# A change to a kernel

A Trainium2 kernel in raw Bass. Each change is traced through the code before it is run; then its result is given, and at the end why.

## The inputs

From the reference program:

~~~python
kernel_name = 'mk_cond_seq_d4_seqx_r4_e9a80c'
~~~

The reference program's inputs, by name, type and shape:

~~~text
x: float32 [4, 512, 288]
cond_1152: float32 [4, 288]
L0_cond_w_adaln: float32 [288, 1728]
L0_cond_b_adaln: float32 [1728]
L0_cond_w_qkv: float32 [288, 864]
L0_cond_b_qkv: float32 [864]
L0_cond_w_proj: float32 [288, 288]
L0_cond_b_proj: float32 [288]
L0_cond_w_gate: float32 [288, 4]
L0_cond_w1: float32 [4, 288, 1152]
L0_cond_b1: float32 [4, 1152]
L0_cond_w2: float32 [4, 1152, 288]
L0_cond_b2: float32 [4, 288]
L1_cond_W_qkv: float32 [288, 864]
L1_cond_b_qkv: float32 [864]
L1_cond_W_proj: float32 [288, 288]
L1_cond_b_proj: float32 [288]
L1_cond_W_fc1: float32 [288, 1152]
L1_cond_b_fc1: float32 [1152]
L1_cond_W_fc2: float32 [1152, 288]
L1_cond_b_fc2: float32 [288]
L1_cond_W_ada: float32 [288, 1728]
L1_cond_b_ada: float32 [1728]
L2_cond_P: float32 [288, 64]
L2_cond_W: float32 [2016, 288]
L2_cond_b: float32 [2016]
L3_cond_ln1_w: float32 [288]
L3_cond_ln1_b: float32 [288]
L3_cond_wq: float32 [288, 288]
L3_cond_wk: float32 [288, 288]
L3_cond_wv: float32 [288, 288]
L3_cond_wo: float32 [288, 288]
L3_cond_wo_b: float32 [288]
L3_cond_ln2_w: float32 [288]
L3_cond_ln2_b: float32 [288]
L3_cond_fc1_w: float32 [288, 1152]
L3_cond_fc1_b: float32 [1152]
L3_cond_fc2_w: float32 [1152, 288]
L3_cond_fc2_b: float32 [288]
L3_cond_ada_w: float32 [288, 1728]
L3_cond_ada_b: float32 [1728]
~~~

## The kernel

This version passes the check below. Parts that the changes do not touch are left out, as marked.

~~~python
from contextlib import ExitStack
import numpy as np
import concourse.bass as bass
from concourse import mybir
ALU = mybir.AluOpType
ACT = mybir.ActivationFunctionType
AX = mybir.AxisListType
F32 = mybir.dt.float32
F32R = mybir.dt.float32r
I32 = mybir.dt.int32
B, N, C = 4, 512, 288
NH = 16
HD = C // NH
HID = 4 * C
NE = 4
RD = 64
P = 128
# ... lines 18 to 24 stand in the diff
NU = TT * HG
SCALE = float(HD) ** -0.5
# ... lines 27 to 29 left out
NL = 3
MOD = 6 * C
COL_LN = 8
COL_FC = COL_LN + 4 * KC
NCOL = COL_FC + NE * NJ
# ... lines 35 to 75 left out
def banks_of_other_work():
    table = {}
    n = 0
    for g in range(NG):
        for kt in range(TT):
            for place in "ABC":
                for kind, arg in other_work(g, kt, place, True, True, True):
                    if kind[:2] in ("LN", "to"):
                        continue
                    table[kind, (g + arg) % NG if kind in ("Pq", "Pk", "R", "on", "ob") else arg] = 5 + n % 3
# ... lines 86 to 91 stand in the diff
def kernel_body(nc, a, out):
    modd = nc.dram_tensor("mod_rows", [NL, B, MOD], F32).ap()
    qkd = nc.dram_tensor("qk_rows", [2, HG, HD, 4, N], F32).ap()
    vd = nc.dram_tensor("skew_rows", [B, RD * RD], F32).ap()
    with ExitStack() as ctx:
        base = [nc.sbuf_base + 31 & ~31]
        def put(name, shape, dt, at):
            size = 4 * int(np.prod(shape[1:]))
            assert at + size <= nc.sbuf_usable_end, (name, at + size)
            return nc.alloc_sbuf_tensor_at(name, shape, dt, offset=at), at + (size + 31 & ~31)
        def keep(name, shape, dt=F32):
            t, base[0] = put(name, shape, dt, base[0])
# ... lines 104 to 122 stand in the diff
        qk = keep("qk", [GR, 2, 4, N], F32R)
        vaug = keep("vaug", [P, TT, NH, 32])
# ... lines 125 to 129 left out
        selden = keep("selden", [P, HG])
        tmpx = keep("tmpx", [P, C])
        nmT = keep("nmT", [2 * HG, 2, N], F32R)
        cw = keep("cw", [P, B * TT, NE])
# ... lines 134 to 136 left out
        U = keep("U", [CW, KC, RD])
# ... lines 138 to 145 left out
        region = base[0]
        qs, at = put("qs", [P, NH, N], F32R, region)
# ... lines 148 to 170 stand in the diff
        eye8, at = put("eye8", [RD, 2, B, RD], F32, at)
        assert at <= nc.sbuf_usable_end
# ... lines 173 to 186 stand in the diff
        block = ctx.enter_context(nc.Block())
        @block.sync
# ... lines 189 to 195 stand in the diff
            def load_wf(k):
                src = a["w_skew"][:, k * 1024:(k + 1) * 1024]
                sp.dma_start(wf[0:CW, k % 2, 0:2, :], src[0:2 * CW].rearrange("(c p) n -> p c n", p=CW)).then_inc(S[f"ld_wf{k % 2}"], 16)
                sp.dma_start(wf[:, k % 2, 2, :], src[2 * CW:C + 1]).then_inc(S[f"ld_wf{k % 2}"], 16)
            def load_ada(l):
                src = a["w_ada"][l]
                sp.dma_start(ada[0:CW, l % 2, 0:2, :], src[0:2 * CW].rearrange("(c p) n -> p c n", p=CW)).then_inc(S[f"ld_ada{l % 2}"], 16)
                sp.dma_start(ada[:, l % 2, 2, :], src[2 * CW:C + 1]).then_inc(S[f"ld_ada{l % 2}"], 16)
# ... lines 204 to 207 left out
            for k in (2, 3):
                sp.wait_ge(S["skew_mm"], 2 * (k - 1))
                load_wf(k)
            sp.wait_ge(S["mod_mm"], 4)
# ... lines 212 to 214 left out
            sp.dma_start(skew[:, :, :], vd.rearrange("b (i j) -> i b j", i=RD)).then_inc(S["ld_skew"], 16)
            for l in range(NL):
                if l == 2:
                    sp.wait_ge(S["xr_done"], TT * B)
                sp.wait_ge(S["mod_stored"], 16 * NL)
# ... lines 220 to 230 stand in the diff
                             onesr[:, :].bitcast(F32).unsqueeze(1).to_broadcast([2, NH * TT, P])).then_inc(S["ones_ld"], 16)
                def stack(G, g):
                    sp.wait_ge(S["lo_done"], G * 2 + 2)
                    sp.wait_ge(S["pv_done"], G * TT + TT)
                    sp.dma_start(qkd[g % 2].rearrange("h d a n -> (h d) a n"), qk[:, g % 2, :, :].bitcast(F32)).then_inc(S["qk_st"], 16)
                    sp.wait_ge(S["qk_st"], G * 16 + 16)
                    for to, parts in ((qs, (0, 0, 1, 1)), (ks, (2, 3, 2, 3))):
                        for row, part in enumerate(parts):
                            sp.dma_start(to[HD * row:HD * row + HD, HG * g:HG * g + HG, :].bitcast(F32),
                                         qkd[g % 2, :, :, part, :].rearrange("h d n -> d h n")).then_inc(S[f"stack_ld{g}"], 16)
# ... lines 241 to 257 left out
                sp.wait_ge(S["h2_ready"], KC * B * (l + 1))
                if l == 0:
                    sp.wait_ge(S["cw_ready"], B)
                sp.wait_ge(S["xa_done"], 16 * (l + 1))
# ... lines 262 to 275 stand in the diff
        @block.gpsimd
        def _(pool):
# ... lines 278 to 284 stand in the diff
            g.tensor_copy(U[0:RD, 0, :], ident[0:RD, 0:RD]).then_inc(S["hh_step"], 1)
            g.memset(hs[:, 1:2], -1.0).then_inc(S["hh_step"], 1)
            pool.wait_ge(S["hh_step"], HH_START)
            pool.wait_ge(S["ld_p"], 16)
# ... lines 289 to 325 left out
            with pool.Fori(0, RD) as i:
# ... lines 327 to 340 left out
                assert n[0] == HH_BWD, n
        @block.tensor
        def _(pe):
# ... lines 344 to 350 stand in the diff
                if n % 2 == 0:
                    pe.wait_ge(S[f"ld_wf{n // 2 % 2}"], 32 * (n // 4 + 1))
                if n >= 4:
                    pe.wait_ge(S["skew_out"], n - 3)
                for c in range(KC):
                    k = CW + (c == KC - 1)
# ... lines 357 to 363 stand in the diff
                if l:
                    pe.wait_ge(S["mod_cp"], 4 * l)
                for n in range(4):
# ... lines 367 to 370 left out
                    ins.then_inc(S["mod_mm"], 1)
                if l:
# ... lines 373 to 383 stand in the diff
                ins = tr(ps[0:RD, 1, b * RD:(b + 1) * RD], skew[:, b, :], ident[0:RD, 0:RD])
            ins.then_inc(S["sk_tr"], 1)
            def pair_products(to, left, right):
# ... lines 387 to 390 left out
                ins.then_inc(S["ex_mm"], 1)
            for i in range(TAYLOR - 1):
                pe.wait_ge(S["ex_ev"], i + 1)
                pair_products(2 + i % 2, sx, ey[:, i % 2])
            with pe.Fori(0, DOUBLINGS // 2) as i:
                for u in range(2):
                    wait_alone(pe, S["ex_ev"], i * 2 + (TAYLOR + u), S["pe_passed"])
                    e = ey[:, (TAYLOR - 1 + u) % 2]
                    pair_products(2 + (TAYLOR - 1 + u) % 2, e, e)
            def attention_work(l, b, prev, nxt):
# ... lines 401 to 439 left out
                def turn_layernorm(which, c, i):
                    ready, done, read = (("xn1_ready", "tr1_done", "h1_ready"), ("xn2_ready", "tr2_done", "h2_ready"))[which - 1]
# ... lines 442 to 449 stand in the diff
                    if t == 0:
# ... lines 451 to 454 left out
                def gate_logits(i, bb):
                    n = bank_free("lg", 0, "lg_cp", i + 1)
                    pe.wait_ge(S["h2_ready"], i * KC + KC)
# ... lines 458 to 546 left out
                def end():
# ... lines 548 to 554 left out
                    if l == 0:
                        gate_logits(it, b)
# ... lines 557 to 577 stand in the diff
                    ins = tr(ps[0:RD, 3, c * CW:(c + 1) * CW], U[:, c, :], ident[0:CW, 0:CW])
                ins.then_inc(S["u_tr"], 1)
                pe.wait_ge(S["u_cp"], 1)
                for b in range(B):
                    pe.wait_ge(S["evac_done"], 16 * (NE + 1) + TT)
# ... lines 583 to 585 left out
                with pe.Fori(0, B) as b:
                    pe.wait_ge(S["xc_done"], b * TT + TT)
                    for c in range(KC):
                        for t in range(TT):
                            ins = tr(ps[0:CW, c, t * P:(t + 1) * P], xn[:, t, c * CW:(c + 1) * CW], ident[:, :])
# ... lines 591 to 597 stand in the diff
                        ins = mm(ps[:, 4 + t, 0:C], zT[:, t * P:(t + 1) * P], EUt[:, bass.ds(b, 1), :].rearrange("p a n -> p (a n)"), start=True, stop=True)
                        ins.then_inc(S["r_mm"], 1)
            for l in range(NL):
                if l == 2:
                    rotation()
                pe.wait_ge(S["ld_w"], 48 * (l + 1))
# ... lines 604 to 607 left out
                attention_work(l, B - 1, True, False)[1]()
# ... lines 609 to 623 stand in the diff
            for n in range(8):
                act.wait_ge(S["skew_mm"], n + 1)
                if n >= 2:
                    act.wait_ge(S[f"skew_stored{n % 2}"], 16 * (n // 2))
                A(vsb[:, n % 2, :], ps[0:B, n % 4, :], ACT.Copy).then_inc(S["skew_out"], 1)
                act.wait_ge(S["skew_out"], n + 1)
                act.dma_start(vd[:, n * 512:(n + 1) * 512], vsb[:, n % 2, :]).then_inc(S[f"skew_stored{n % 2}"], 16)
            for l in range(NL):
                if l:
                    act.wait_ge(S["mod_stored"], 16 * l)
                    act.wait_ge(S["mod_tr"], l)
                for n in range(4):
# ... lines 636 to 641 stand in the diff
                def high_part(g, what):
# ... lines 643 to 647 left out
                    A(qk[:, g % 2, 2 * what, :], ps[0:GR, BANK[("Pq", "Pk")[what], g % NG], :], ACT.Identity,
                      bias=cols[0:GR, l, NG * what + g % NG:NG * what + g % NG + 1]).then_inc(S["hi_done"], 1)
                def maxima_out(g):
                    act.wait_ge(S["nm_tr"], G + (g + 1))
                    A(nmT[:, g % 2, :], ps[0:2 * HG, BANK["R", g % NG], :], ACT.Copy).then_inc(S["nmT_ready"], 1)
                def layernorm_out(which, c, i, bb):
                    act.wait_ge(S[f"tr{which}_done"], i * KC + (c + 1 + 2 * KC * (which == 2)))
                    if which == 1:
                        act.wait_ge(S["v_mm"], i * TT) if not (isinstance(i, int) and i == 0) else None
# ... lines 657 to 663 stand in the diff
                    act.wait_ge(S["oT_ready"], G + (g + 1))
                    A(oc[:, :], bank(4), ACT.Copy).then_inc(S["oc_done"], 1)
                def exps(g, kt, which):
                    for i in which:
                        act.wait_ge(S["st_mm"], G * NU + (NU * g + kt * HG + i + 1))
                        act.wait_ge(S["pv_done"], G * TT + (TT * g + kt + 15))
                        A(pT[:, kt % 2 * HG + i, :], bank(2 + i % 2), ACT.Exp, scale=SCALE).then_inc(S["exp_done"], 1)
                def logits_out(i):
                    act.wait_ge(S["lg_mm"], i + 1)
                    A(lgT[:, :], ps[0:NE, BANK["lg", 0], :], ACT.Copy).then_inc(S["lg_cp"], 1)
                def top2_exp(i):
                    act.wait_ge(S["tk_in"], i + 1)
                    A(tk[:, 1, :, :], tk[:, 1, :, :], ACT.Exp).then_inc(S["tk_exp"], 1)
# ... lines 677 to 702 left out
                def end():
# ... lines 704 to 706 left out
                    if l == 0:
# ... lines 708 to 720 stand in the diff
                    A(hU[:, :], ps[0:RD, 3, 0:C], ACT.Copy).then_inc(S["u_cp"], 1)
                    act.wait_ge(S["eu_mm"], 1)
                    A(EUt[:, :, :], ps[0:RD, 4:8, 0:C], ACT.Copy).then_inc(S["eu_cp"], 1)
# ... lines 724 to 730 stand in the diff
                attention_work(l, 0, False, True)[0]()
                attention_work(l, 0, False, True)[1]()
                with act.Fori(1, B - 1) as b:
# ... lines 734 to 763 stand in the diff
            vt = ps[0:RD, 1, 0:B * RD].rearrange("p (b j) -> p b j", b=B)
            V.tensor_tensor(skew[:, :, :], skew[:, :, :], vt, ALU.subtract).then_inc(S["sk_dve"], 1)
            dve.wait_ge(S["sk_dve"], 1)
            for h in range(2):
                V.tensor_scalar(sx[:, h, :, :], skew[:, :, :], (1 - 2 * h) * 2.0 ** -DOUBLINGS, None, ALU.mult).then_inc(S["sk_dve"], 1)
            dve.wait_ge(S["sk_dve"], 3)
            def flat(t):
                return t.rearrange("p h b j -> p (h b j)")
            V.scalar_tensor_tensor(out=flat(ey[:, 0]), in0=flat(sx[:, :, :, :]), scalar=1.0 / TAYLOR, in1=flat(eye8[:, :, :, :]),
                                   op0=ALU.mult, op1=ALU.add).then_inc(S["ex_ev"], 1)
            for i in range(TAYLOR - 1):
                k = TAYLOR - 1 - i
                dve.wait_ge(S["ex_mm"], i + 1)
# ... lines 777 to 780 left out
                    V.tensor_copy(flat(ey[:, (i + 1) % 2]), ps[0:RD, 2 + i % 2, :]).then_inc(S["ex_ev"], 1)
# ... lines 782 to 790 left out
            def layernorm(which, i, b, eps, parts, xn_free=None):
# ... lines 792 to 812 left out
                if "c" in parts:
                    assert k[0] == LN_STEPS, k
# ... lines 815 to 822 stand in the diff
                return gates[:, bass.ds(b, 1), :].rearrange("p a n -> p (a n)")
            def attention_work(l, b, prev, nxt):
                G, it = b * NG + B * NG * l, b + B * l
                def low_part(g, what):
                    dve.wait_ge(S["hi_done"], G * 2 + (2 * g + what + 1))
                    V.scalar_tensor_tensor(out=qk[:, g % 2, 2 * what + 1, :], in0=ps[0:GR, BANK[("Pq", "Pk")[what], g % NG], :],
                                           scalar=cols[0:GR, l, NG * what + g % NG:NG * what + g % NG + 1],
                                           in1=qk[:, g % 2, 2 * what, :].bitcast(F32), op0=ALU.add, op1=ALU.subtract).then_inc(S["lo_done"], 1)
                def maxima(g, qt, which):
                    for i in which:
                        dve.wait_ge(S["max_mm"], G * NU + (NU * g + qt * HG + i + 1))
                        V.tensor_reduce(mx[:, g % NG, qt, i:i + 1], bank(i % 2), AX.X, ALU.max).then_inc(S["mx_done"], 1)
# ... lines 835 to 843 left out
                    V.tensor_tensor(vaug[:, t, :, 0:HD], ps[:, BANK["V", t], 0:C].rearrange("p (h d) -> p h d", h=NH),
                                    rows_b[:, 0, :].rearrange("p (h d) -> p h d", h=NH), ALU.add).then_inc(S["v_ready"], 1)
# ... lines 846 to 904 left out
            def top2(b, lt_bank):
# ... lines 906 to 929 left out
                dve.wait_ge(S["tk_r"], b + 1)
# ... lines 931 to 970 stand in the diff
                    dve.wait_ge(S["xr_done"], 16)
                dve.wait_ge(S["ld_gate"], 32 * l + 16)
                dve.wait_ge(S["ld_w"], 48 * (l + 1))
                attention_work(l, 0, False, True)[0]()
                attention_work(l, 0, False, True)[1]()
                with dve.Fori(1, B - 1) as b:
                    attention_work(l, b, True, True)[1]()
# ... lines 978 to 988 stand in the diff
    x = {k: np.asarray(v) for k, v in inputs.items()}
    f = np.float32
    def split_heads(w):
# ... lines 992 to 997 stand in the diff
    proj_b = [x["L0_cond_b_proj"], x["L1_cond_b_proj"], x["L3_cond_wo_b"]]
# ... lines 999 to 1003 left out
    cols = np.zeros((P, NL, NCOL), f)
# ... lines 1005 to 1011 stand in the diff
    w_skew = np.zeros((C + 1, RD * RD), f)
    w_skew[:C, iu * RD + ju] = x["L2_cond_W"].T
    w_skew[C, iu * RD + ju] = x["L2_cond_b"]
    low = np.zeros((P, TT, NE, NE), f)
# ... lines 1016 to 1033 stand in the diff
    aps = {k: nc.dram_tensor(f"in_{k}", v.shape, mybir.dt.from_np(v.dtype), kind="ExternalInput").ap() for k, v in arrays.items()}
    out = nc.dram_tensor("out", (B, N, C), F32, kind="ExternalOutput").ap()
# ... lines 1036 to 1038 left out
~~~

## The check

Each version is built for the chip and then run in the instruction-level simulator with its race detector on. The run must end, and the outputs must be finite and agree with the reference within bounds. A version can fail by a data race, a semaphore race, a deadlock, NaN or inf, wrong values, a read of memory that it has not written, or a refusal by the build. The simulator fills memory that was never written with NaN and refuses most reads of bytes that still belong to an earlier tile.

## Change 1, to the kernel above

~~~diff
--- before.py
+++ after.py
@@ -18,7 +18,11 @@
 TT = N // P
 KC = 3
 CW = C // KC
+REP = 4
+CR = C - 2 * P
 NJ = HID // P
+NQ = 3
+NJP = NJ // NQ
 HG = 4
 NG = NH // HG
 GR = HG * HD
@@ -86,6 +90,8 @@
                     n += 1
     return table
 BANK = banks_of_other_work()
+def weights_at(j, first, last):
+    return [k for k, at, when in ((0, 6, last), (1, 0, first), (2, 4, first)) if when and j == at]
 def wait_alone(eng, sem, value, passed):
     eng.wait_ge(sem, value)
     eng.sem_inc(passed, 1)
@@ -104,19 +110,21 @@
             return t
         xres = keep("xres", [P, B * TT, C])
         gates = keep("gates", [P, B, C])
-        h2T = keep("h2T", [CW, KC, B * N])
-        wqkv = keep("wqkv", [CW, KC, 3 * C])
+        h2T = keep("h2T", [P, KC, B * N])
+        wqkv = keep("wqkv", [P, KC, 3 * C])
         wproj = keep("wproj", [P, NG, C])
         rows_b = keep("rows_b", [P, 2, C])
         cols = keep("cols", [P, NL, NCOL])
-        modcol = keep("modcol", [CW, NL, 4, KC, B])
+        modcol = keep("modcol", [P, NL, 4, KC, B])
         ident = keep("ident", [P, P])
         lowmask = keep("lowmask", [P, TT, NE, NE])
         onesr = keep("onesr", [2, P], F32R)
-        wgate = keep("wgate", [CW, KC, NE])
+        wgate = keep("wgate", [P, KC, NE])
+        masks = keep("masks", [P, 2])
         silu = keep("silu", [CW + 1, KC, B])
-        xn = keep("xn", [P, TT, C])
-        hT = keep("hT", [CW, KC, N])
+        lgT, _ = put("lgT", [NE, N], F32, base[0])
+        xn = keep("xn", [P, TT, KC * P])
+        hT = keep("hT", [P, KC, N])
         stats = keep("stats", [P, TT, 6])
         mv = keep("mv", [P, TT, 2])
         nwt = keep("nwt", [P, 4, TT])
@@ -148,23 +156,31 @@
         ks, at = put("ks", [P, NH, N], F32R, at)
         oT, at = put("oT", [P, NG, N], F32, at)
         pT, at = put("pT", [P, 2 * HG, N], F32, at)
-        lgT, at = put("lgT", [NE, N], F32, at)
         shared = at
-        acc, at = put("acc", [P, B * TT, C], F32, region)
-        w1, at = put("w1", [CW, KC, HID], F32, at)
-        w2, at = put("w2", [P, NJ, C], F32, at)
-        gT, at = put("gT", [P, NJ, N], F32, at)
-        b2b, at = put("b2b", [P, C], F32, at)
+        w1h, at = put("w1h", [P, 2, HID], F32R, region)
+        w1l, at2 = put("w1l", [P, KC, HID], F32R, at)
+        w1raw, at = put("w1raw", [P, KC, HID], F32, at)
+        w1t, at = put("w1t", [P, NJP * P], F32R, at)
+        w2h, at = put("w2h", [P, NJ, C], F32R, at)
+        w2l, at2 = put("w2l", [P, NJ, C], F32R, at)
+        w2raw, at = put("w2raw", [P, NJ, C], F32, at)
+        hh, at = put("hh", [P, KC, N], F32R, at)
+        hl, at = put("hl", [P, KC, N], F32R, at)
+        gf, at = put("gf", [P, 3, N], F32, at)
+        gh, at = put("gh", [P, 3, N], F32R, at)
+        gl, at = put("gl", [P, 3, N], F32R, at)
+        b2b, at = put("b2b", [P, 2, C], F32, at)
         tmp, at = put("tmp", [P, TT, C], F32, at)
         assert at <= shared
         zT, at = put("zT", [RD, N], F32, region)
         EUt, at = put("EUt", [RD, B, C], F32, at)
         hU, at = put("hU", [RD, C], F32, at)
-        assert at <= region + 4 * B * TT * C
+        assert at <= shared
         ada, at = put("ada", [CW + 1, 2, KC, MOD], F32, region)
         wf, at = put("wf", [CW + 1, 2, KC, 1024], F32, at)
         vsb, at = put("vsb", [B, 2, 512], F32, at)
         modsb, at = put("modsb", [B, MOD], F32, at)
+        modx, at = put("modx", [B, 6, P], F32, at)
         skew, at = put("skew", [RD, B, RD], F32, at)
         sx, at = put("sx", [RD, 2, B, RD], F32, at)
         ey, at = put("ey", [RD, 2, 2, B, RD], F32, at)
@@ -173,14 +189,15 @@
         ps = ctx.enter_context(nc.psum_tensor("ps", [P, 8, N], F32))
         def bank(i):
             return ps[:, i, :]
-        names = """ld_const ld_x ld_cond ld_wf0 ld_wf1 ld_ada0 ld_ada1 ld_skew ld_gate ld_w ld_mlp ld_p silu_done
-            skew_mm skew_out skew_stored0 skew_stored1 sk_tr sk_dve ex_mm ex_ev mod_mm mod_cp mod_stored mod_tr md_step
-            ln1_step ln2_step xn1_ready xn2_ready tr1_done tr2_done h1_ready h2_ready
+        names = """ld_const ld_x ld_cond ld_wf0 ld_wf1 ld_ada0 ld_ada1 ld_skew ld_gate ld_w ld_p silu_done
+            skew_mm skew_out skew_stored0 skew_stored1 sk_tr sk_dve ex_mm ex_ev mod_mm mod_cp mod_rep mod_stored mod_tr md_step
+            ln1_step ln2_step xn1_ready xn2_ready xc1_ready xc2_ready tr1_done tr2_done h1_ready h2_ready
             qk_mm hi_done lo_done qk_st stack_ld0 stack_ld1 stack_ld2 stack_ld3 ones_ld
             v_mm v_ready max_mm mx_done nh_done nm_ready nm_tr nmT_ready nm_ld0 nm_ld1 st_mm exp_done pv_done
             oc_done on_mm rec_done rbc_ready ob_tr oT_ready pj_mm xa_t xa_g xa_done
             lg_mm lg_cp lg_tr tk_step tk_in tk_exp tk_r cw_ready
-            fc1_mm gelu_done fc2_mm evac_done acc_done gm_done xm_done
+            ld_wp0 ld_wp1 ld_wp2 ld_b2 hi_w w1_ready w2_ready hh_done hs_done
+            fc1_mm gf_done gh_done gl_done fc2_mm evac_done gm_done xm_done
             hh_step u_tr u_cp eu_mm eu_cp xc_done xt_tr xt_cp z_mm z_cp r_mm xr_done
             out_done setup_done pool_passed dve_passed pe_passed""".split()
         S = {n: ctx.enter_context(nc.semaphore(n)) for n in names}
@@ -189,7 +206,7 @@
         def _(sp):
             for dst, src in ((ident[:, :], a["ident"]), (cols[:, :, :], a["cols"]),
                              (lowmask[:, :, :, :], a["lowmask"]),
-                             (wgate[:, :, :], a["w_gate"].rearrange("(c p) e -> p c e", p=CW)),
+                             (wgate[:, :, :], a["w_gate"].rearrange("c p e -> p c e")), (masks[:, :], a["masks"]),
                              (onesr[:, :].bitcast(F32), a["ones"]), (selden[:, :], a["selden"]), (eye8[:, :, :, :], a["eye8"])):
                 sp.dma_start(dst, src).then_inc(S["ld_const"], 16)
             sp.dma_start(silu[0:CW, :, :], a["condT"].rearrange("(c p) b -> p c b", p=CW)).then_inc(S["ld_cond"], 16)
@@ -220,11 +237,11 @@
                 if l == 0:
                     sp.wait_ge(S["setup_done"], 1)
                 else:
-                    sp.wait_ge(S["fc2_mm"], 16 * (NE + l - 1) + TT)
+                    sp.wait_ge(S["fc2_mm"], NJ * B * (NE + l - 1) + 3)
                 if l:
-                    sp.wait_ge(S["xm_done"], 16 * l)
+                    sp.wait_ge(S["xm_done"], TT * B * (NE + l - 1))
                 sp.dma_start(gates[:, :, :], modd[l, :, 2 * C:3 * C].partition_broadcast(P)).then_inc(S["ld_gate"], 16)
-                sp.dma_start(wqkv[:, :, :], a["wqkv"][l].rearrange("(c p) n -> p c n", p=CW)).then_inc(S["ld_w"], 16)
+                sp.dma_start(wqkv[:, :, :], a["wqkv"][l].rearrange("c p n -> p c n")).then_inc(S["ld_w"], 16)
                 sp.dma_start(wproj[:, :, :], a["wproj"][l].rearrange("g p n -> p g n")).then_inc(S["ld_w"], 16)
                 sp.dma_start(rows_b[:, :, :], a["rows_b"][l].partition_broadcast(P)).then_inc(S["ld_w"], 16)
                 sp.dma_start(ks[4 * HD:4 * HD + 2, :, :].rearrange("r h (t n) -> r (h t) n", n=P).bitcast(F32),
@@ -262,14 +279,18 @@
                 sp.dma_start(gates[:, :, :], modd[l, :, 5 * C:6 * C].partition_broadcast(P)).then_inc(S["ld_gate"], 16)
                 for e in range(NE if l == 0 else 1):
                     p = e if l == 0 else NE + l - 1
-                    if e:
-                        sp.wait_ge(S["fc2_mm"], 16 * p + TT)
-                        sp.wait_ge(S["evac_done"], 16 * p + TT)
-                    sp.dma_start(w1[:, :, :], a["w1"][p].rearrange("(c p) n -> p c n", p=CW)).then_inc(S["ld_mlp"], 16)
-                    sp.dma_start(w2[:, :, :], a["w2"][p].rearrange("(j p) n -> p j n", p=P)).then_inc(S["ld_mlp"], 16)
-                    sp.dma_start(b2b[:, :], a["b2"][p].partition_broadcast(P)).then_inc(S["ld_mlp"], 16)
+                    sp.wait_ge(S["evac_done"], max(0, TT * B * (p - 1)) + TT)
+                    sp.dma_start(b2b[:, p % 2, :], a["b2"][p].partition_broadcast(P)).then_inc(S["ld_b2"], 16)
+                    for k in range(NQ):
+                        if e:
+                            sp.wait_ge(S["fc1_mm"], NJ * (B * p - 1) + NJP * (k + 1))
+                            sp.wait_ge(S["fc2_mm"], NJ * (B * p - 1) + NJP * (k + 1) + 3)
+                        sp.dma_start(w1raw[:, :, NJP * P * k:NJP * P * (k + 1)],
+                                     a["w1"][p][:, :, NJP * P * k:NJP * P * (k + 1)].rearrange("c p n -> p c n")).then_inc(S[f"ld_wp{k}"], 16)
+                        sp.dma_start(w2raw[:, NJP * k:NJP * (k + 1), :],
+                                     a["w2"][p][NJP * P * k:NJP * P * (k + 1)].rearrange("(j p) n -> p j n", p=P)).then_inc(S[f"ld_wp{k}"], 16)
             with sp.Fori(0, B) as b:
-                sp.wait_ge(S["xm_done"], b * TT + (2 * TT * B + TT))
+                sp.wait_ge(S["xm_done"], b * TT + (TT * B * (NE + 1) + TT))
                 sp.dma_start(out.rearrange("b (t p) c -> p (b t) c", p=P)[:, bass.ds(b * TT, TT), :],
                              xres[:, bass.ds(b * TT, TT), :]).then_inc(S["out_done"], 16)
             sp.wait_ge(S["out_done"], 16 * B)
@@ -278,7 +299,7 @@
             g = nc.gpsimd
             RED = bass.bass_isa.ReduceOp.add
             pool.dma_start(hA[:, :, :], a["P"].rearrange("(c p) d -> p c d", p=CW)).then_inc(S["ld_p"], 16)
-            pool.wait_ge(S["ld_const"], 16 * 7)
+            pool.wait_ge(S["ld_const"], 16 * 8)
             g.memset(hs[:, :], 0.5).then_inc(S["hh_step"], 1)
             g.memset(U[:, :, :], 0.0).then_inc(S["hh_step"], 1)
             pool.wait_ge(S["hh_step"], 2)
@@ -344,7 +365,7 @@
             mm, tr = nc.tensor.matmul, nc.tensor.transpose
             pe.sem_inc(S["tr2_done"], 2 * KC)
             pe.sem_inc(S["pv_done"], 16)
-            pe.sem_inc(S["fc2_mm"], TT)
+            pe.sem_inc(S["fc2_mm"], 3)
             pe.sem_inc(S["xt_tr"], KC)
             pe.wait_ge(S["silu_done"], 2)
             for n in range(8):
@@ -357,7 +378,7 @@
                     ins = mm(ps[0:B, n % 4, :], silu[0:k, c, :], wf[0:k, (n // 2) % 2, c, (n % 2) * 512:(n % 2) * 512 + 512],
                              start=(c == 0), stop=(c == KC - 1))
                 ins.then_inc(S["skew_mm"], 1)
-            pe.wait_ge(S["ld_const"], 16 * 7)
+            pe.wait_ge(S["ld_const"], 16 * 8)
             MC = MOD // 4
             for l in range(NL):
                 pe.wait_ge(S[f"ld_ada{l % 2}"], 32 * (l // 2 + 1))
@@ -373,11 +394,12 @@
                     pe.wait_ge(S["md_step"], 18 * l)
                 else:
                     pe.wait_ge(S["skew_out"], 8)
-                pe.wait_ge(S["mod_cp"], 4 * (l + 1))
+                pe.wait_ge(S["mod_rep"], l + 1)
                 for s, sec in enumerate((0, 1, 3, 4)):
                     for c in range(KC):
                         q = (s * KC + c) * B
-                        ins = tr(ps[0:CW, 0, q:q + B], modsb[:, sec * C + c * CW:sec * C + (c + 1) * CW], ident[0:B, 0:B])
+                        ins = tr(ps[:, 0, q:q + B], modsb[:, sec * C + c * P:sec * C + c * P + P] if c < 2 else modx[:, sec, :],
+                                 ident[0:B, 0:B])
                 ins.then_inc(S["mod_tr"], 1)
             pe.wait_ge(S["ld_skew"], 16)
             for b in range(B):
@@ -442,8 +464,10 @@
                     n = bank_free(f"T{which}", c, read, i * KC + (c + 1))
                     if c == 0:
                         pe.wait_ge(S[ready], i * TT + TT)
+                    if c == KC - 1:
+                        pe.wait_ge(S[f"xc{which}_ready"], i + 1)
                     for t in range(TT):
-                        ins = tr(ps[0:CW, n, t * P:(t + 1) * P], xn[:, t, c * CW:(c + 1) * CW], ident[:, :])
+                        ins = tr(ps[:, n, t * P:(t + 1) * P], xn[:, t, c * P:(c + 1) * P], ident[:, :])
                     ins.then_inc(S[done], 1)
                 def projection(t, i):
                     n = bank_free("pj", t, "xa_t", i * TT + (t + 1))
@@ -557,21 +581,38 @@
                         turn_logits(it)
                     all_read()
                 return start, steps, end
-            def mlp(p, b):
+            def fc1(p, first, it, j):
+                if first and j % NJP == 0:
+                    pe.wait_ge(S["w1_ready"], NQ * p + j // NJP + 1)
+                pe.wait_ge(S["gh_done"], it * NJ + (j + 1))
+                o = j * P
+                for c in range(KC):
+                    if j == 0:
+                        pe.wait_ge(S["hs_done"], it * KC + (c + 1))
+                    pairs = ((w1h, hh), (w1h, hl), (w1l, hh)) if c < 2 else ((w1l, hl),)
+                    for n, (w, h) in enumerate(pairs):
+                        ins = mm(bank(j % 3), w[:, c, o:o + P], h[:, c, :], start=(c == 0 and n == 0), stop=(c == KC - 1))
+                ins.then_inc(S["fc1_mm"], 1)
+            def fc2(p, first, it, j):
+                if first and j % NJP == 0:
+                    pe.wait_ge(S["w2_ready"], NQ * p + j // NJP + 1)
+                pe.wait_ge(S["gl_done"], it * NJ + (j + 4))
+                for t in range(TT):
+                    if j == 0:
+                        pe.wait_ge(S["evac_done"], it * TT + (t + 1))
+                    for n, (g, w) in enumerate(((gh, w2h), (gh, w2l), (gl, w2h))):
+                        ins = mm(ps[:, 4 + t, 0:C], g[:, j % 3, t * P:(t + 1) * P], w[:, j, :], start=(j == 0 and n == 0),
+                                 stop=(j == NJ - 1 and n == 2))
+                ins.then_inc(S["fc2_mm"], 1)
+            def mlp(p, b, first, prev):
                 it = b + B * p
                 for j in range(NJ):
-                    if j >= 3:
-                        pe.wait_ge(S["gelu_done"], it * NJ + (j - 2))
-                    for c in range(KC):
-                        ins = mm(bank(j % 3), w1[:, c, j * P:(j + 1) * P], h2T[:, c, bass.ds(b * N, N)], start=(c == 0), stop=(c == KC - 1))
-                    ins.then_inc(S["fc1_mm"], 1)
-                pe.wait_ge(S["evac_done"], it * TT + TT)
-                for t in range(TT):
-                    for j in range(NJ):
-                        if t == 0:
-                            pe.wait_ge(S["gelu_done"], it * NJ + (j + 1))
-                        ins = mm(ps[:, 4 + t, 0:C], gT[:, j, t * P:(t + 1) * P], w2[:, j, :], start=(j == 0), stop=(j == NJ - 1))
-                    ins.then_inc(S["fc2_mm"], 1)
+                    fc1(p, first, it, j)
+                    if j == 1 and prev:
+                        fc2(p - first, False, it - 1, NJ - 1)
+                    if j >= 2:
+                        fc2(p, first, it, j - 2)
+                fc2(p, first, it, NJ - 2)
             def rotation():
                 pe.wait_ge(S["hh_step"], HH_START + RD * (HH_FWD + HH_BWD))
                 for c in range(KC):
@@ -591,7 +632,7 @@
                         ins.then_inc(S["xt_tr"], 1)
                     for c in range(KC):
                         pe.wait_ge(S["xt_cp"], b * KC + (c + 1))
-                        ins = mm(ps[0:RD, 3, :], U[:, c, :], hT[:, c, :], start=(c == 0), stop=(c == KC - 1))
+                        ins = mm(ps[0:RD, 3, :], U[:, c, :], hT[0:CW, c, :], start=(c == 0), stop=(c == KC - 1))
                     ins.then_inc(S["z_mm"], 1)
                     pe.wait_ge(S["z_cp"], b + 1)
                     for t in range(TT):
@@ -609,15 +650,16 @@
                 attention_work(l, B - 1, True, False)[2]()
                 for e in range(NE if l == 0 else 1):
                     p = e if l == 0 else NE + l - 1
-                    pe.wait_ge(S["ld_mlp"], 48 * (p + 1))
-                    pe.wait_ge(S["h2_ready"], KC * B * (l + 1))
-                    with pe.Fori(0, B) as b:
-                        mlp(p, b)
+                    mlp(p, 0, True, e > 0)
+                    with pe.Fori(1, B) as b:
+                        mlp(p, b, False, True)
+                fc2(p, False, B * p + B - 1, NJ - 1)
         @block.scalar
         def _(act):
             A = nc.scalar.activation
             act.sem_inc(S["exp_done"], 2)
             act.sem_inc(S["oc_done"], 1)
+            act.sem_inc(S["gh_done"], 3)
             act.dma_start(xres[:, :, :], a["x"].rearrange("b (t p) c -> p (b t) c", p=P)).then_inc(S["ld_x"], 16)
             act.wait_ge(S["ld_cond"], 16)
             A(silu[0:CW, :, :], silu[0:CW, :, :], ACT.Silu).then_inc(S["silu_done"], 1)
@@ -636,6 +678,8 @@
                     act.wait_ge(S["mod_mm"], 4 * l + n + 1)
                     A(modsb[:, n * (MOD // 4):(n + 1) * (MOD // 4)], ps[0:B, 4 + n, 0:MOD // 4], ACT.Copy).then_inc(S["mod_cp"], 1)
                 act.wait_ge(S["mod_cp"], 4 * l + 4)
+                A(modx[:, :, :].rearrange("b s (r c) -> b s r c", c=CR), modsb[:, :].rearrange("b (s c) -> b s c", c=C)[:, :, 2 * P:C].unsqueeze(2)
+                  .to_broadcast([B, 6, REP, CR]), ACT.Copy).then_inc(S["mod_rep"], 1)
                 act.dma_start(modd[l], modsb[:, :]).then_inc(S["mod_stored"], 16)
             def attention_work(l, b, prev, nxt):
                 G, it = b * NG + B * NG * l, b + B * l
@@ -657,7 +701,7 @@
                         dst = hT[:, c, :]
                     else:
                         dst = h2T[:, c, bass.ds(bb * N, N)]
-                    A(dst, ps[0:CW, BANK[f"T{which}", c], :], ACT.Identity, bias=modcol[:, l, 2 * which - 2, c, bass.ds(bb, 1)],
+                    A(dst, ps[:, BANK[f"T{which}", c], :], ACT.Identity, bias=modcol[:, l, 2 * which - 2, c, bass.ds(bb, 1)],
                       scale=modcol[:, l, 2 * which - 1, c, bass.ds(bb, 1)]).then_inc(S[f"h{which}_ready"], 1)
                 def sums_out(g):
                     act.wait_ge(S["pv_done"], G * TT + (TT * (g + 1) + 16))
@@ -708,13 +752,25 @@
                         logits_out(it)
                         top2_exp(it)
                 return start, steps, end
-            def mlp(l, e, p, b):
+            def weights_high(p, k):
+                act.wait_ge(S[f"ld_wp{k}"], 32 * (p + 1))
+                o = slice(NJP * P * k, NJP * P * (k + 1))
+                if NQ * p + k:
+                    act.wait_ge(S["w1_ready"], NQ * p + k)
+                A(w1h[:, :, o], w1raw[:, 0:2, o], ACT.Copy).then_inc(S["hi_w"], 1)
+                A(w1t[:, :], w1raw[:, 2, o], ACT.Copy).then_inc(S["hi_w"], 1)
+                A(w2h[:, NJP * k:NJP * (k + 1), :], w2raw[:, NJP * k:NJP * (k + 1), :], ACT.Copy).then_inc(S["hi_w"], 1)
+            def mlp(l, e, p, b, first, last):
                 it = b + B * p
-                act.wait_ge(S["fc2_mm"], it * TT + TT)
                 for j in range(NJ):
+                    for k in weights_at(j, first, last):
+                        weights_high(p + (k == 0), k)
                     act.wait_ge(S["fc1_mm"], it * NJ + (j + 1))
-                    A(gT[:, j, :], bank(j % 3), ACT.Gelu if l == 2 else ACT.Gelu_apprx_tanh,
-                      bias=cols[:, l, COL_FC + NJ * e + j:COL_FC + NJ * e + j + 1]).then_inc(S["gelu_done"], 1)
+                    act.wait_ge(S["gl_done"], it * NJ + (j + 1))
+                    act.wait_ge(S["fc2_mm"], it * NJ + (j + 1))
+                    gelu, bias = ACT.Gelu if l == 2 else ACT.Gelu_apprx_tanh, cols[:, l, COL_FC + NJ * e + j:COL_FC + NJ * e + j + 1]
+                    A(gf[:, j % 3, :], bank(j % 3), gelu, bias=bias).then_inc(S["gf_done"], 1)
+                    A(gh[:, j % 3, :], bank(j % 3), gelu, bias=bias).then_inc(S["gh_done"], 1)
             for l in range(NL):
                 if l == 2:
                     act.wait_ge(S["u_tr"], 1)
@@ -724,7 +780,7 @@
                     with act.Fori(0, B) as b:
                         for c in range(KC):
                             act.wait_ge(S["xt_tr"], b * KC + (KC + c + 1))
-                            A(hT[:, c, :], ps[0:CW, c, :], ACT.Copy).then_inc(S["xt_cp"], 1)
+                            A(hT[0:CW, c, :], ps[0:CW, c, :], ACT.Copy).then_inc(S["xt_cp"], 1)
                         act.wait_ge(S["z_mm"], b + 1)
                         A(zT[:, :], ps[0:RD, 3, :], ACT.Copy).then_inc(S["z_cp"], 1)
                 act.wait_ge(S["md_step"], 18 * (l + 1))
@@ -734,30 +790,36 @@
                     attention_work(l, b, True, True)[1]()
                 attention_work(l, B - 1, True, False)[1]()
                 attention_work(l, B - 1, True, False)[2]()
-                for e in range(NE if l == 0 else 1):
+                passes = NE if l == 0 else 1
+                for e in range(passes):
                     p = e if l == 0 else NE + l - 1
-                    with act.Fori(0, B) as b:
-                        mlp(l, e, p, b)
+                    if e == 0:
+                        weights_high(p, 0)
+                    mlp(l, e, p, 0, True, False)
+                    with act.Fori(1, B - 1) as b:
+                        mlp(l, e, p, b, False, False)
+                    mlp(l, e, p, B - 1, False, e + 1 < passes)
         @block.vector
         def _(dve):
             V = nc.vector
             dve.sem_inc(S["evac_done"], TT)
             dve.sem_inc(S["oT_ready"], 1)
+            dve.sem_inc(S["gl_done"], 3)
             V.memset(silu[CW:CW + 1, :, :], 1.0).then_inc(S["silu_done"], 1)
             V.memset(vaug[:, :, :, :], 1.0)
-            dve.wait_ge(S["ld_const"], 16 * 7)
+            dve.wait_ge(S["ld_const"], 16 * 8)
             for l in range(NL):
                 dve.wait_ge(S["mod_tr"], l + 1)
-                tp = ps[0:CW, 0, 0:4 * KC * B].rearrange("p (s c b) -> p s c b", s=4, c=KC)
+                tp = ps[:, 0, 0:4 * KC * B].rearrange("p (s c b) -> p s c b", s=4, c=KC)
                 for s in (0, 2):
                     for c in range(KC):
-                        lnw = cols[0:CW, l, COL_LN + 3 * s + c:COL_LN + 3 * s + c + 1]
-                        lnb = cols[0:CW, l, COL_LN + 3 * s + KC + c:COL_LN + 3 * s + KC + c + 1]
+                        lnw = cols[:, l, COL_LN + 3 * s + c:COL_LN + 3 * s + c + 1]
+                        lnb = cols[:, l, COL_LN + 3 * s + KC + c:COL_LN + 3 * s + KC + c + 1]
                         V.tensor_scalar(modcol[:, l, s + 1, c, :], tp[:, s + 1, c, :], 1.0, lnw, ALU.add, ALU.mult).then_inc(S["md_step"], 1)
-                        V.tensor_scalar(stats[0:CW, 0, 0:B], tp[:, s + 1, c, :], 1.0, lnb, ALU.add, ALU.mult).then_inc(S["md_step"], 1)
+                        V.tensor_scalar(stats[:, 0, 0:B], tp[:, s + 1, c, :], 1.0, lnb, ALU.add, ALU.mult).then_inc(S["md_step"], 1)
                         k = (l * 2 + s // 2) * KC + c
                         dve.wait_ge(S["md_step"], 3 * k + 2)
-                        V.tensor_tensor(modcol[:, l, s, c, :], stats[0:CW, 0, 0:B], tp[:, s, c, :], ALU.add).then_inc(S["md_step"], 1)
+                        V.tensor_tensor(modcol[:, l, s, c, :], stats[:, 0, 0:B], tp[:, s, c, :], ALU.add).then_inc(S["md_step"], 1)
                         dve.wait_ge(S["md_step"], 3 * k + 3)
             dve.wait_ge(S["ld_skew"], 16)
             dve.wait_ge(S["sk_tr"], 1)
@@ -815,8 +877,11 @@
                     if xn_free:
                         dve.wait_ge(*xn_free)
                     for t in range(TT):
-                        V.tensor_scalar(xn[:, t, :], xrow(b, t), mv[:, t, 0:1], y[:, t:t + 1],
+                        V.tensor_scalar(xn[:, t, 0:C], xrow(b, t), mv[:, t, 0:1], y[:, t:t + 1],
                                         ALU.subtract, ALU.mult).then_inc(S[f"xn{which}_ready"], 1)
+                    dve.wait_ge(S[f"xn{which}_ready"], i * TT + TT)
+                    V.tensor_copy(xn[:, :, C:KC * P].rearrange("p t (r c) -> p t r c", c=CR),
+                                  xn[:, :, 2 * P:C].unsqueeze(2).to_broadcast([P, TT, REP - 1, CR])).then_inc(S[f"xc{which}_ready"], 1)
             def xrow(b, t):
                 return xres[:, bass.ds(b * TT + t, 1), :].rearrange("p a n -> p (a n)")
             def gate_row(b):
@@ -931,40 +996,70 @@
                 V.tensor_tensor(cw[:, bass.ds(b * TT, TT), :], sel, tkm[:, 0, :].unsqueeze(2).to_broadcast([P, TT, NE]),
                                 ALU.mult).then_inc(S["cw_ready"], 1)
                 assert k[0] == 9, k
-            def mlp(l, e, p, b):
+            def split_input(i, b):
+                if not (isinstance(i, int) and i == 0):
+                    dve.wait_ge(S["fc1_mm"], i * NJ)
+                for c in range(KC):
+                    V.tensor_copy(hh[:, c, :], h2T[:, c, bass.ds(b * N, N)]).then_inc(S["hh_done"], 1)
+                for c in range(KC):
+                    dve.wait_ge(S["hh_done"], i * KC + (c + 1))
+                    src = h2T[:, c, bass.ds(b * N, N)]
+                    if c < 2:
+                        V.tensor_tensor(hl[:, c, :], src, hh[:, c, :].bitcast(F32), ALU.subtract).then_inc(S["hs_done"], 1)
+                    else:
+                        V.scalar_tensor_tensor(out=hl[:, c, :], in0=hh[:, c, :].bitcast(F32), scalar=masks[:, 0:1], in1=src,
+                                               op0=ALU.mult, op1=ALU.add).then_inc(S["hs_done"], 1)
+            def weights_low(p, k):
+                o, q = slice(NJP * P * k, NJP * P * (k + 1)), slice(NJP * k, NJP * (k + 1))
+                n = 3 * (NQ * p + k)
+                dve.wait_ge(S["hi_w"], n + 2)
+                V.tensor_tensor(w1l[:, 0:2, o], w1raw[:, 0:2, o], w1h[:, :, o].bitcast(F32), ALU.subtract)
+                V.scalar_tensor_tensor(out=w1l[:, 2, o], in0=w1t[:, :].bitcast(F32), scalar=masks[:, 1:2], in1=w1raw[:, 2, o],
+                                       op0=ALU.mult, op1=ALU.add).then_inc(S["w1_ready"], 1)
+                dve.wait_ge(S["hi_w"], n + 3)
+                V.tensor_tensor(w2l[:, q, :], w2raw[:, q, :], w2h[:, q, :].bitcast(F32), ALU.subtract).then_inc(S["w2_ready"], 1)
+            def bias_out(p, i):
+                dve.wait_ge(S["fc2_mm"], i * NJ + (NJ + 3))
+                for t in range(TT):
+                    if t == 0:
+                        dve.wait_ge(S["xm_done"], i * TT + 1) if not (isinstance(i, int) and i == 0) else None
+                    V.tensor_tensor(tmp[:, t, :], ps[:, 4 + t, 0:C], b2b[:, p % 2, :], ALU.add).then_inc(S["evac_done"], 1)
+            def add_mlp(l, e, i, b, t):
+                dve.wait_ge(S["evac_done"], i * TT + (TT + t + 1))
+                src = tmp[:, t, :]
+                if l == 0:
+                    V.scalar_tensor_tensor(out=src, in0=src, scalar=cw[:, bass.ds(b * TT + t, 1), e:e + 1].rearrange("p a n -> p (a n)"),
+                                           in1=gate_row(b), op0=ALU.mult, op1=ALU.mult).then_inc(S["gm_done"], 1)
+                else:
+                    V.tensor_tensor(src, src, gate_row(b), ALU.mult).then_inc(S["gm_done"], 1)
+                dve.wait_ge(S["gm_done"], i * TT + (t + 1))
+                V.tensor_tensor(xrow(b, t), xrow(b, t), src, ALU.add).then_inc(S["xm_done"], 1)
+            def mlp(l, e, p, b, prev, next_batch, first, last):
                 it = b + B * p
-                fin = (e == NE - 1) or l > 0
-                fi = b + B * l
-                for t in range(TT):
-                    dve.wait_ge(S["fc2_mm"], it * TT + (TT + t + 1))
-                    V.tensor_tensor(tmp[:, t, :], ps[:, 4 + t, 0:C], b2b[:, :], ALU.add).then_inc(S["evac_done"], 1)
-                    dve.wait_ge(S["evac_done"], it * TT + (TT + t + 1))
-                    src = tmp[:, t, :]
-                    if l == 0:
-                        row = acc[:, bass.ds(b * TT + t, 1), :].rearrange("p a n -> p (a n)")
-                        wgt = cw[:, bass.ds(b * TT + t, 1), e:e + 1].rearrange("p a n -> p (a n)")
-                        if e == 0:
-                            V.tensor_scalar(row, src, wgt, None, ALU.mult).then_inc(S["acc_done"], 1)
-                        else:
-                            V.scalar_tensor_tensor(out=row, in0=src, scalar=wgt, in1=row, op0=ALU.mult, op1=ALU.add).then_inc(S["acc_done"], 1)
-                        dve.wait_ge(S["acc_done"], it * TT + (t + 1))
-                        src = row
-                    if fin:
-                        V.tensor_tensor(tmp[:, t, :], src, gate_row(b), ALU.mult).then_inc(S["gm_done"], 1)
-                        dve.wait_ge(S["gm_done"], fi * TT + (t + 1))
-                        V.tensor_tensor(xrow(b, t), xrow(b, t), tmp[:, t, :], ALU.add).then_inc(S["xm_done"], 1)
+                for j in range(NJ):
+                    for k in weights_at(j, first, last):
+                        weights_low(p + (k == 0), k)
+                    if j == NJ - 1 and next_batch is not None:
+                        split_input(it + 1, next_batch)
+                    dve.wait_ge(S["gh_done"], it * NJ + (j + 4))
+                    V.tensor_tensor(gl[:, j % 3, :], gf[:, j % 3, :], gh[:, j % 3, :].bitcast(F32), ALU.subtract).then_inc(S["gl_done"], 1)
+                    if prev is not None:
+                        if j == 1:
+                            bias_out(prev[0], it - 1)
+                        if 2 <= j < 2 + TT:
+                            add_mlp(l, prev[1], it - 1, prev[2], j - 2)
             dve.wait_ge(S["ld_x"], 16)
             dve.wait_ge(S["mod_stored"], 16 * NL)
             for l in range(NL):
                 if l == 1:
-                    dve.wait_ge(S["xm_done"], 16)
+                    dve.wait_ge(S["xm_done"], TT * B * NE)
                 if l == 2:
                     with dve.Fori(0, B) as b:
                         for t in range(TT):
-                            dve.wait_ge(S["xm_done"], 32)
+                            dve.wait_ge(S["xm_done"], TT * B * (NE + 1))
                             if t == 0:
                                 dve.wait_ge(S["xt_tr"], b * KC + KC)
-                            V.tensor_copy(xn[:, t, :], xrow(b, t)).then_inc(S["xc_done"], 1)
+                            V.tensor_copy(xn[:, t, 0:C], xrow(b, t)).then_inc(S["xc_done"], 1)
                         for t in range(TT):
                             dve.wait_ge(S["r_mm"], b * TT + (t + 1))
                             V.tensor_tensor(xrow(b, t), xrow(b, t), ps[:, 4 + t, 0:C], ALU.add).then_inc(S["xr_done"], 1)
@@ -978,11 +1073,21 @@
                 attention_work(l, B - 1, True, False)[1]()
                 attention_work(l, B - 1, True, False)[2]()
                 dve.wait_ge(S["ld_gate"], 32 * l + 32)
-                for e in range(NE if l == 0 else 1):
+                dve.wait_ge(S["h2_ready"], KC * B * (l + 1))
+                passes = NE if l == 0 else 1
+                for e in range(passes):
                     p = e if l == 0 else NE + l - 1
-                    dve.wait_ge(S["ld_mlp"], 48 * (p + 1))
-                    with dve.Fori(0, B) as b:
-                        mlp(l, e, p, b)
+                    dve.wait_ge(S["ld_b2"], 16 * (p + 1))
+                    if e == 0:
+                        weights_low(p, 0)
+                        split_input(B * p, 0)
+                    mlp(l, e, p, 0, (p - 1, e - 1, B - 1) if e else None, 1, True, False)
+                    with dve.Fori(1, B - 1) as b:
+                        mlp(l, e, p, b, (p, e, b - 1), b + 1, False, False)
+                    mlp(l, e, p, B - 1, (p, e, B - 2), 0 if e + 1 < passes else None, False, e + 1 < passes)
+                bias_out(p, B * p + B - 1)
+                for t in range(TT):
+                    add_mlp(l, e, B * p + B - 1, B - 1, t)
 def kernel(**inputs):
     import concourse.bacc as bacc
     from concourse.bass_utils import run_bass_kernel_spmd
@@ -992,6 +1097,12 @@
         o = np.zeros((NH, 32, C), f)
         o[:, :HD] = w.reshape(NH, HD, C)
         return o.reshape(NG, P, C)
+    def chunks(w, times):
+        o = np.zeros((KC, P, w.shape[1]), f)
+        o[0:2] = w[:2 * P].reshape(2, P, -1)
+        for i in range(times):
+            o[2, CR * i:CR * (i + 1)] = w[2 * P:]
+        return o
     qkv_w = [x["L0_cond_w_qkv"], x["L1_cond_W_qkv"], np.concatenate([x["L3_cond_wq"], x["L3_cond_wk"], x["L3_cond_wv"]], 1)]
     qkv_b = [x["L0_cond_b_qkv"], x["L1_cond_b_qkv"], np.zeros(3 * C, f)]
     proj_w = [x["L0_cond_w_proj"], x["L1_cond_W_proj"], x["L3_cond_wo"]]
@@ -1005,7 +1116,7 @@
     for l in range(NL):
         cols[:GR, l, 0:2 * NG] = qkv_b[l][:2 * C].reshape(2 * NG, GR).T
         for i, v in enumerate(ln[l]):
-            cols[:CW, l, COL_LN + KC * i:COL_LN + KC * (i + 1)] = v.reshape(KC, CW).T
+            cols[:, l, COL_LN + KC * i:COL_LN + KC * (i + 1)] = chunks(v[:, None], REP)[:, :, 0].T
         for e, v in enumerate(fc1_b[l]):
             cols[:, l, COL_FC + NJ * e:COL_FC + NJ * (e + 1)] = v.reshape(NJ, P).T
     iu, ju = np.triu_indices(RD, k=1)
@@ -1016,18 +1127,20 @@
     low[:, :] = np.tril(np.ones((NE, NE), f), -1)
     selden = np.zeros((P, HG), f)
     selden[32 * np.arange(HG) + HD, np.arange(HG)] = 1
+    masks = np.zeros((P, 2), f)
+    masks[32:64, 0] = masks[96:, 0] = masks[64:, 1] = -1
     eye8 = np.zeros((RD, 2, B, RD), f)
     eye8[np.arange(RD), :, :, np.arange(RD)] = 1
     arrays = {
-        "x": x["x"], "condT": x["cond_1152"].T, "w_gate": x["L0_cond_w_gate"],
+        "x": x["x"], "condT": x["cond_1152"].T, "w_gate": chunks(x["L0_cond_w_gate"], 1),
         "w_ada": np.stack([np.concatenate([w, b[None]], 0) for w, b in zip(ada_w, ada_b)]),
         "w_skew": w_skew, "P": x["L2_cond_P"], "cols": cols,
-        "wqkv": np.stack(qkv_w), "wproj": np.stack([split_heads(w) for w in proj_w]),
+        "wqkv": np.stack([chunks(w, 1) for w in qkv_w]), "wproj": np.stack([split_heads(w) for w in proj_w]),
         "rows_b": np.stack([np.stack([qb[2 * C:], pb]) for qb, pb in zip(qkv_b, proj_b)]),
-        "w1": np.concatenate([x["L0_cond_w1"], x["L1_cond_W_fc1"][None], x["L3_cond_fc1_w"][None]]),
+        "w1": np.stack([chunks(w, REP) for w in (*x["L0_cond_w1"], x["L1_cond_W_fc1"], x["L3_cond_fc1_w"])]),
         "w2": np.concatenate([x["L0_cond_w2"], x["L1_cond_W_fc2"][None], x["L3_cond_fc2_w"][None]]),
         "b2": np.concatenate([x["L0_cond_b2"], x["L1_cond_b_fc2"][None], x["L3_cond_fc2_b"][None]]),
-        "ident": np.eye(P, dtype=f), "lowmask": low, "ones": np.ones((2, P), f), "eye8": eye8, "selden": selden,
+        "ident": np.eye(P, dtype=f), "lowmask": low, "ones": np.ones((2, P), f), "eye8": eye8, "selden": selden, "masks": masks,
     }
     arrays = {k: np.ascontiguousarray(v) for k, v in arrays.items()}
     nc = bacc.Bacc("TRN2", target_bir_lowering=False, num_devices=1)
~~~

### Trace

1. The hunks in order.
   - Constants: REP=4, CR=288-256=32, NQ=3, NJP=9/3=3.
   - `weights_at` schedules the weight thirds.
   - Kept buffers: h2T, wqkv, modcol, wgate and hT go to 128 partitions, xn to 384 columns. masks is new, and lgT now shares the bytes of xn.
   - Region: acc, w1, w2 and gT give way to w1h/w1l/w1raw/w1t, w2h/w2l/w2raw, hh/hl, gf/gh/gl and a two-slot b2b. modx is new.
   - Semaphores: ld_mlp, gelu_done and acc_done go. mod_rep, xc1/xc2_ready, ld_wp0-2, ld_b2, hi_w, w1/w2_ready, hh/hs_done and gf/gh/gl_done come.
   - SP: eight constant loads, weight thirds and new counts on fc2_mm and xm_done.
   - PE: transposes of 128 columns, fc1 and fc2 interleaved on banks 0-2 and 4-7.
   - ACT: modx, the high parts, two gelus.
   - DVE: replicated columns, the low parts, `bias_out` and `add_mlp` one batch late.
   - Host: `chunks`, masks.

2. Space. From region, w1h takes 9216 bytes, w1raw 13824, w1t 1536, w2h 10368, w2raw 10368, hh+hl 12288, gf+gh+gl 18432, b2b 2304 and tmp 4608, in all 82944. `shared` is 32768+32768+8192+16384=90112, so `assert at <= shared` holds. The setup layout ends at 41472+24576+4096+6912+3072+1024+2048+4096+2048=89344, below 90112. Kept memory grows by 1568 while the attention region shrinks by 2048.

3. Is the replicated arithmetic right? The third chunk holds four copies of 32 channels. masks column 0 is -1 on rows 32-63 and 96-127, so hl holds high, low, high, low. Column 1 is -1 from row 64, so w1l holds high, high, low, low. The four row blocks therefore give all four products in `((w1l, hl),)`. wqkv and wgate use `chunks(..., 1)` with zeros in the copies, which adds nothing there. The values agree.

4. Are all of xn's new columns written before PE reads them? DVE writes 288-383 after `dve.wait_ge(S[f"xn{which}_ready"], i * TT + TT)`, and PE waits `xc{which}_ready` at i+1 before c=2. modx has a similar line: PE waits `mod_rep` l+1, and ACT waits mod_tr l before rewriting modsb and modx. Both close.

5. lgT over xn. ACT writes lgT after lg_mm, which follows h2_ready and so the transposes of that xn. Whether the next layernorm can write xn before PE turns lgT depends on lines left out, so no finding rests on it.

6. Constant loads: ident, cols, lowmask, wgate, masks, onesr, selden and eye8 make 8, matching `16 * 8`.

7. fc1 bank reuse. gh_done starts at 3. At it=0, j=3 PE waits for 4, so gh of j=0 is done. gf of j=0 was issued before it on ACT, whose queue is strict FIFO. Bank 0 is free then. gl_done also starts at 3, and fc2 at j waits it*9+j+4, which is gl of that j.

8. Weight thirds. The reload of third k for pass p waits fc1_mm at 9(4p-1)+3(k+1) and fc2_mm three above. For p=1, k=2 that is 36 and 39, so fc2 of it=3, j=8 must be done. PE issues it at j=1 of the next pass through `fc2(p - first, False, it - 1, NJ - 1)`, and ACT needs the load only at j=4. No cycle arises there. w1t is reused only after `act.wait_ge(S["w1_ready"], NQ * p + k)`.

9. ld_b2. At p=0 SP waits evac_done for 4, and at p=1 `max(0, TT * B * (p - 1)) + TT` is again 4, met from the start by `dve.sem_inc(S["evac_done"], TT)`. Both b2b loads can be in flight while DVE waits ld_b2 for 16. The Trainium skill on DMA says that two DMAs in flight on one semaphore can meet a wait for the first by increments of both. This is a possible semaphore race, depending on how the two loads overlap and on how the detector treats loads on one queue.

10. The late bias. `bias_out(p, i)` waits fc2_mm at 9i+12. At i=0 this is 3 plus nine, reached when fc2 of it=0, j=8 is done. PE issues that at it=1 after fc1 j=1, so this wait is met. Next comes `dve.wait_ge(S["xm_done"], i * TT + 1) if not (isinstance(i, int) and i == 0) else None`. What is xm_done then?

11. The only printed increment of xm_done is the last line of `add_mlp`, one per t. Is there a head start? DVE opens with sem_inc on evac_done, oT_ready and gl_done, ACT with exp_done, oc_done and gh_done, and PE with four others, none of them xm_done. The final SP wait also fits none: at b=3 it asks 12+80+4=96, while B*(NE+2)*TT=24*4=96 increments exist. The layer 1 wait of 64 equals 4*4*4.

12. Trips on DVE in pass 0. At b=0 prev is None, so neither bias_out nor add_mlp runs and xm_done is 0. In `dve.Fori(1, B - 1)` at b=1, j=1, the call is `bias_out(prev[0], it - 1)` with it-1 built from the loop register. The isinstance test is false, the wait is emitted, and its value is 0*4+1=1. The first add_mlp stands at j=2, after this wait on the same engine. DVE stands there for ever.

13. Would a later trip differ, if this one were passed? At i=2 the wait asks 9, while adds of batches 0 and 1 give 8; the ninth is add_mlp(2), which follows. The count is one too high on every trip, a middle one and the last included.

14. The others then stop. evac_done stays at 4; PE at it=1, j=2 calls fc2 j=0, which after t=0 would need more evac_done: its first wait is 1*4+1=5, and 4 is present. SP never sees xm_done 64.

15. Ranking. The stop in step 12 depends on no schedule: one engine waits for its own later increment. The ld_b2 overlap of step 9 lies earlier in time but is only possible, since it needs a detector that sets two loads of one queue against each other. The forecast is a deadlock in the second batch of the first MLP pass.

Verdict before the run: it deadlocks (chance of passing: 3 in 100).

### Result

The version failed with a semaphore race.

~~~text
SemaphoreRace: DVE (I-15681) waits for semaphore $179 ld_b2 >= 16, which can be met by SP (I-353) (incremented it to 16) and also by SP (I-361) (incremented it to 32): on hardware the wait may pass after either.
~~~

## Trying a fix

Step 9 found it: `ld_b2` >= 16 is DVE's wait for pass 0; SP's two `b2b` loads, reaching 16 and 32, are unordered. SP must wait for 16 * p before load p. Steps 10 to 13 show a hidden deadlock: `xm_done` must ask i * TT, without the one.

~~~diff
--- before.py
+++ after.py
@@ -281,4 +281,6 @@
                     p = e if l == 0 else NE + l - 1
                     sp.wait_ge(S["evac_done"], max(0, TT * B * (p - 1)) + TT)
+                    if p:
+                        sp.wait_ge(S["ld_b2"], 16 * p)
                     sp.dma_start(b2b[:, p % 2, :], a["b2"][p].partition_broadcast(P)).then_inc(S["ld_b2"], 16)
                     for k in range(NQ):
@@ -1023,5 +1025,5 @@
                 for t in range(TT):
                     if t == 0:
-                        dve.wait_ge(S["xm_done"], i * TT + 1) if not (isinstance(i, int) and i == 0) else None
+                        dve.wait_ge(S["xm_done"], i * TT) if not (isinstance(i, int) and i == 0) else None
                     V.tensor_tensor(tmp[:, t, :], ps[:, 4 + t, 0:C], b2b[:, p % 2, :], ALU.add).then_inc(S["evac_done"], 1)
             def add_mlp(l, e, i, b, t):
~~~

Each `b2b` load is now issued only after all earlier ones landed, so no later increment can meet DVE's wait. SP waits on its own finished loads, which closes no cycle. At batch i DVE has made i * TT adds, exactly the new `xm_done` count, and all reads of `tmp` are covered. No space is added. The remaining risk is `lgT` over `xn`, whose order rests on lines left out. Chance of passing: 72 in 100.

The patched version passed the check.

The run confirms that both patched waits hold in the simulator; the patched version was not run on a chip. The first hunk cures the race and gives up the overlap of the first two `b2b` loads. From p=2 on its wait adds no needed order. Up to p=4 the `evac_done` target already follows DVE's wait for the pass before. At p=5 that target, 68, is met at the end of layer 0, but SP's earlier wait for `xm_done` 80 follows DVE's wait for pass 4. Two semaphores by p % 2 would also do. No run tested the `xm_done` hunk alone. The fear for `lgT` rested on left-out lines.

## Why change 1 failed

For a wait for at least a count, a further increment is safe if it is ordered after that wait or after the increments it counted. The Trainium skill's page on DMA denies completion order per issuing engine. Before the change, `sp.wait_ge(S["evac_done"], 16 * p + TT)` held each later expert's loads behind DVE's evacuations of the pass before, and so behind DVE's `ld_mlp` wait. The new target, one pass looser, gives nothing at p=1, because the head start meets it.

The second fault has its own rule: an engine cannot wait for a count that only its own later instruction completes. `tmp` needs the adds of the batches before i, which are i * TT.

Chip harm from the race is unclear. The wait may pass early, but the p=1 load fills the other slot, and `bias_out` reads only after fc2, which follows weight loads whose semaphore writes the page calls strongly ordered per engine.

The trace in hindsight. Step 9 reached the fault but left it "depending on how the two loads overlap". Step 15 then ranked it below the hang as "only possible, since it needs a detector that sets two loads of one queue against each other". The check names a semaphore race as a failure, and the page that step 9 cites denies completion order on one issuing engine. The two targets of 4 and the absence of waits between the loads were already in hand. DVE also meets this wait before the first batch, ahead of the hang.

The hang of steps 10 to 13 is sound by the printed count. It was not seen in a run, since the race stopped the version first. The patched version asks `i * TT` and does not have it.

Step 14 is misworded: fc2 j=0 at it=1 blocks already at t=0, asking evac_done 5 against 4, not after it.

To carry over. When a double-buffered load counts all its passes on one semaphore, check that the second load is held until the first has landed or the consumer's wait for it has passed. A gate holds nothing at those targets that a head start already meets.
